# A change to a kernel

A Trainium2 kernel in raw Bass. Each change is traced through the code before it is run; then its result is given, and at the end why.

## The inputs

From the reference program:

~~~python
kernel_name = 'mk_adj_preln_d2_adj_r2_659172'
_drawn_inputs = setup_inputs
def setup_inputs(seed: int=0):
    np.random.seed(seed)
    _w = jnp.asarray
    def _rec_inputs():
        import jax
        import jax.numpy as jnp
        _gk = jax.random.key(seed)
        x = -0.0005207 + 1.001 * jax.random.normal(jax.random.fold_in(_gk, 1), (8192, 128), jnp.float32)
        _a = jax.random.bernoulli(jax.random.fold_in(_gk, 2), 0.00195312, (8192, 8192))
        _a = jnp.logical_or(_a, jnp.swapaxes(_a, -1, -2))
        _a = jnp.logical_or(_a, jnp.eye(8192, dtype=bool))
        _af = _a.astype(jnp.float32)
        adj = _af
        return (x, adj)
    x, adj = _rec_inputs()
    def _L0_gnn_setup():
        import jax, jax.numpy as jnp
        import numpy as np
        N = 4096
        D = 128
        ALPHA = 0.2
        NEG_INF = -9000000000000000.0
        key = jax.random.key(seed)
        k1, k2, k3, k4, k5, k6 = jax.random.split(key, 6)
        inputs = jax.random.normal(k1, (N, D), dtype=jnp.float32)
        adj = (jax.random.uniform(k2, (N, N)) < 32.0 / N).astype(jnp.float32)
        adj = jnp.maximum(adj, jnp.eye(N, dtype=jnp.float32))
        cmt_weight = jax.random.uniform(k3, (N, 1), dtype=jnp.float32)
        W = jax.random.normal(k4, (D, D), dtype=jnp.float32) * (1.0 / np.sqrt(D))
        a1 = jax.random.normal(k5, (D, 1), dtype=jnp.float32) * 0.1
        a2 = jax.random.normal(k6, (D, 1), dtype=jnp.float32) * 0.1
        return {'inputs': inputs, 'adj': adj, 'cmt_weight': cmt_weight, 'W': W, 'a1': a1, 'a2': a2}
    _L0_gnn_all = _L0_gnn_setup()
    _L0_gnn_in = {k: v for k, v in _L0_gnn_all.items() if k in ('cmt_weight', 'W', 'a1', 'a2')}
    del _L0_gnn_all
    def _L1_gnn_setup():
        import jax, jax.numpy as jnp
        import numpy as np
        N = 10000
        D = 128
        F = 128
        K = F // 8
        key = jax.random.key(seed)
        k1, k2, k3, k4, k5 = jax.random.split(key, 5)
        h = jax.random.normal(k1, (N, D), dtype=jnp.float32)
        adj = jax.random.uniform(k2, (N, N), dtype=jnp.float32)
        W1 = jax.random.normal(k3, (D, K), dtype=jnp.float32) * 0.05
        W2 = jax.random.normal(k4, (K, D, F), dtype=jnp.float32) * 0.05
        b = jax.random.normal(k5, (K, F), dtype=jnp.float32) * 0.05
        return {'h': h, 'adj': adj, 'W1': W1, 'W2': W2, 'b': b}
    _L1_gnn_all = _L1_gnn_setup()
    _L1_gnn_in = {k: v for k, v in _L1_gnn_all.items() if k in ('W1', 'W2', 'b')}
    del _L1_gnn_all
    return {'x': x, 'adj': adj, 'L0_gnn_cmt_weight': _L0_gnn_in['cmt_weight'], 'L0_gnn_W': _L0_gnn_in['W'], 'L0_gnn_a1': _L0_gnn_in['a1'], 'L0_gnn_a2': _L0_gnn_in['a2'], 'L1_gnn_W1': _L1_gnn_in['W1'], 'L1_gnn_W2': _L1_gnn_in['W2'], 'L1_gnn_b': _L1_gnn_in['b']}
def setup_inputs(seed=0):
    import zlib
    import numpy as np
    out = dict(_drawn_inputs(seed))
    spreads = {}
    factors = {'L0_gnn_a1': 6.427, 'L1_gnn_b': 6.357}
    for name, (base, spread) in spreads.items():
        noise = np.random.default_rng([zlib.crc32(name.encode()), seed]).standard_normal(out[name].shape)
        drawn = base * np.exp(spread * noise) if base else spread * noise
        out[name] = jnp.asarray(drawn.astype(out[name].dtype))
    for name, factor in factors.items():
        out[name] = (out[name] * factor).astype(out[name].dtype)
    return out
~~~

## The kernel

This version passes the check below. Parts that the changes do not touch are left out, as marked.

~~~python
from contextlib import ExitStack
import concourse.bass as bass
from concourse import mybir
FP32 = mybir.dt.float32
BF16 = mybir.dt.bfloat16
FP32R = mybir.dt.float32r
U8 = mybir.dt.uint8
U16 = mybir.dt.uint16
ALU = mybir.AluOpType
ACT = mybir.ActivationFunctionType
AX = mybir.AxisListType
EPS = 1e-5
SLOPE = 0.2
EDGE = 64.0
def build(nc, x, adj, W, a1, a2, W1, W2, b, out):
    N, D = x.shape
# ... lines 17 to 21 left out
    NT = NB * T
    C = T // 2
    HB = 512
# ... lines 25 to 27 left out
    SQ = 32
    A = P // SQ
    COLS = BLK // A
# ... lines 31 to 34 left out
    assert GR == COLS and IT * 2 * A == N // GR
    def group(ib, c):
        return ib // 2 * (2 * A) + ib % 2 + 2 * c
# ... lines 38 to 43 left out
    with ctx:
# ... lines 45 to 48 left out
        def sem(name):
            return ctx.enter_context(nc.semaphore(name))
        adj_sb = sb("adj_sb", [P, A, HT * BLK])
# ... lines 52 to 61 left out
        small = sb("small", [P, HB + D])
# ... lines 63 to 67 left out
        ones = sb("ones", [P, P])
# ... lines 69 to 81 left out
        bcol = sb("bcol", [P, NT])
        qcol = sb("qcol", [P, NT])
        zcol = sb("zcol", [P, NT])
        ext = sb("ext", [P, 2])
        ext2 = sb("ext2", [2, 1])
        extd = sb("extd", [2, 2])
        gmm = sb("gmm", [P, 2])
        shifts = sb("shifts", [P, 3])
        hsum = sb("hsum", [P, 2 * NB])
        hsum1 = sb("hsum1", [P, 1])
        whsum = sb("whsum", [P, D])
        den = sb("den", [P, T])
        empty = sb("empty", [P, T])
        rden = sb("rden", [P, T])
        whx = wh_mask[:, 0:NT * (D + 2)].rearrange("p (n f) -> p n f", f=D + 2)
        wh = whx[:, :, 0:D]
        fcol = whx[:, :, D:D + 2]
        w_sb = wx_sb[:, 0:D]
        wa = wx_sb[:, D:D + 2]
        m8 = wh_mask[:, NT * (D + 2):].bitcast(U8).rearrange("p (s c x) -> p s c x", s=2, c=A)
        m8_squares = wh_mask[:, NT * (D + 2):].rearrange("p (h c t s y) -> p h c t y s", h=2, c=A, t=T, s=SQ)
        mt_squares = mt[:, :, :, :].rearrange("p s c n -> p (s c n)").bitcast(FP32)\
            .rearrange("p (h y t c r) -> p h c t y r", h=2, y=2, t=T, c=A)
        mtb = mt[:, :, :, :].rearrange("p s c n -> p (s c n)").bitcast(U8)\
            .rearrange("p (s c n b) -> p s c n b", s=2, c=2, b=4)
        tr_sb = small[:, 0:D]
        hrep = small[:, D:2 * D]
        zT = small[0:NT, 2 * D:3 * D]
        f1rep = small[:, HB:HB + D]
        b_sb = small[0:K, D:2 * D]
        w1T = small[0:K, 3 * D:4 * D]
        xn8 = p_sb[:, 0:2, :].rearrange("p s (t f) -> p s t f", f=D)
        hT4 = zb[:, :, :].rearrange("p s (g n) -> p s g n", g=2)
        zrow = p_sb[:, 2, :]
        ut_flat = ut[:, :, :].rearrange("p t f -> p (t f)")
        def rows_of(i):
            if i == 0:
                return xt[:, :, :]
            if i < 5:
                return spare[:, i - 1, :].rearrange("p (t f) -> p t f", f=D)
            if i < 7:
                return prod[:, T * (i - 5):T * (i - 4), :]
            return ut_flat[:, 0:T * D].rearrange("p (t f) -> p t f", f=D)
        stat8 = p_sb[:, 3, 0:NT * 6].rearrange("p (t s) -> p t s", s=6)
        mv8 = p_sb[:, 3, NT * 6:NT * 8].rearrange("p (t s) -> p t s", s=2)
        std8 = p_sb[:, 3, NT * 8:NT * 9]
        rstd8 = p_sb[:, 3, NT * 9:NT * 10]
        adj_halves = adj_sb[:, :, :].rearrange("p c (t h n) -> p c t h n", t=T, h=2)
        masks = adj_sb[:, :, :].rearrange("p s n -> p (s n)").bitcast(U8)\
            .rearrange("p (s i c n b) -> p s i c n b", s=4, i=2, c=2, b=4)
        masks_w = adj_sb[:, :, :].rearrange("p s n -> p (s n)").bitcast(U16)\
# ... lines 133 to 136 left out
        mt_ps = [bank("mt_ps0"), bank("mt_ps1")]
# ... lines 138 to 140 left out
        h_ps = bank("h_ps")
        zbf = zb[:, :, :].rearrange("p s n -> p (s n)")
        acc_ps = [*mt_ps, *ot_ps[0:2]]
        y_ps = [*hw_ps, u_ps, h_ps]
        ROW = D + 1
        GROUPS = [(0, 3), (3, 6), (6, 8)]
        NODE = h_ps[:, D:D + K]
        BIAS = h_ps[:, D + K:D + K + D]
        par_in = sem("par_in")
        par1_in = sem("par1_in")
        w2_in = sem("w2_in")
        x_in = [sem(f"x_in{i}") for i in range(NB)]
        consts = sem("consts")
        setup_pe = sem("setup_pe")
        setup_act = sem("setup_act")
        setup_dve = sem("setup_dve")
        stats8 = sem("stats8")
        mv8_done = sem("mv8_done")
        std8_done = sem("std8_done")
        rstd8_done = sem("rstd8_done")
        xn8_done = sem("xn8_done")
        xnT_done = sem("xnT_done")
        hT_done = sem("hT_done")
        wh_done = sem("wh_done")
        wh_copied = sem("wh_copied")
        wh_scaled = sem("wh_scaled")
        xn8_pool = sem("xn8_pool")
# ... lines 168 to 173 stand in the diff
        adj_in = [sem(f"adj_in{c}") for c in range(A)]
        adj_cast = [[sem(f"adj_cast{h}{c}") for c in range(A)] for h in range(2)]
        squared = sem("squared")
        mt_stored = [sem("mt_stored0"), sem("mt_stored1")]
        p_ready = sem("p_ready")
        p_used = [sem(f"p_used{r}") for r in range(4)]
        ot_copied = sem("ot_copied")
        ot_done = sem("ot_done")
        den_step = sem("den_step")
        den_read = sem("den_read")
        xt_in = sem("xt_in")
        u_read = sem("u_read")
        x1_step = sem("x1_step")
        mv_done = sem("mv_done")
        std_done = sem("std_done")
        rstd_done = sem("rstd_done")
        xn_done = sem("xn_done")
        hps_done = sem("hps_done")
        h_done = sem("h_done")
        node_done = sem("node_done")
        node_copied = sem("node_copied")
# ... lines 195 to 228 left out
        first_act = act_count(True, NT, 0)
        def ends_block(jg):
            return isinstance(jg, int) and jg == IT - 1
        def attention_loop(eng, turn, start_block=None, end_block=None, alone=False, loads=False):
            def one_block(ib, finish, last):
                if start_block:
                    start_block(ib, last)
                if alone or not finish:
                    turn(ib * IT, ib, 0, finish, False)
                ahead = 2 if loads and not finish else 1 if alone or not finish else 0
                behind = IT - 2 if loads and last else IT - 1
                if ahead == 2:
                    turn(ib * IT + 1, ib, 1, finish, False)
                with eng.Fori(ahead, behind) as jg:
                    turn(ib * IT + jg, ib, jg, finish, False)
                if behind == IT - 2:
                    turn(ib * IT + behind, ib, behind, finish, False)
                turn(ib * IT + IT - 1, ib, IT - 1, finish, last)
                if end_block:
                    end_block(ib)
            one_block(0, False, False)
# ... lines 250 to 260 stand in the diff
        def load_xt(eng, pb):
            eng.wait_ge(mv_done, T * pb + 1)
            for c in range(A):
                eng.dma_start(xt[c * SQ:(c + 1) * SQ, :, :], x_v[bass.ds(group(pb, c), 1)]
                              .rearrange("g r t f -> (g r) t f")).then_inc(xt_in, 16)
        @block.sync
        def _(sp):
# ... lines 268 to 277 stand in the diff
                    load_quadrants(sp, ib, jg, c, (0, 1))
                    if rows and c == 2:
                        load_xt(sp, ib - 1)
            def turns(ib, first, rows=False):
                for jg in range(first, IT):
                    turn(ib * IT + jg, ib, jg, rows and jg == 1)
            turns(0, 1)
            sp.dma_start(wcat[:, 0:K * D].rearrange("c (k f) -> c k f", f=D),
                         W2.rearrange("k c f -> c k f")).then_inc(w2_in, 16)
            turns(1, 0)
            with sp.Fori(0, NB - 2) as before:
                turns(before + 2, 0, True)
            for c in range(A):
                sp.wait_ge(adj_cast[1][c], NB * IT)
            for p in range(2):
                sp.wait_ge(mt_stored[p], 16 * 2 * IT)
            def load_messages(s):
                o = ORDER[s]
                sp.dma_start(msgs[:, o * T:(o + 1) * T, :, :].rearrange("p n c f -> p (n c f)").bitcast(FP32),
                             msg_d[:, o * T:(o + 1) * T, :].rearrange("p n f -> p (n f)").bitcast(FP32))\
                  .then_inc(msgs_in[s], 16)
            def load_masks(ii, s):
                q = s % 4
                if isinstance(ii, int) and s >= 4:
                    sp.wait_ge(conv_dve, dve_count(True, (s - 3) * T - 1, 1))
                    sp.wait_ge(conv_act, act_count(True, (s - 3) * T - 1, 1))
                elif not isinstance(ii, int):
                    sp.wait_ge(conv_dve, first_dve + (ii - 1) * NT + (s - 3) * T)
                    sp.sem_inc(past_sp, 1)
                    done = act_count(True, (s + 5) * T - 1, 1) if s < 4 else first_act + (s - 3) * T
                    sp.wait_ge(conv_act, (ii - 1) * NT + done)
                    sp.sem_inc(past_sp, 1)
                sp.dma_start(masks_w[:, q, :, :],
                             maskT_d[ORDER[s], bass.ds(2 * ii, 2), :, :].rearrange("i p w -> p i w"))\
                  .then_inc(masks_in[q], 16)
            def load_kept(ii):
                sp.wait_ge(out_ready, ii * 4 + 4)
                sp.dma_start(keeps[:, :, :], keep_d[:, bass.ds(2 * T * ii, 2 * T), :]).then_inc(keeps_in, 16)
            for s in range(4):
                load_masks(0, s)
            sp.wait_ge(squared, A * NB * NB)
            sp.wait_ge(kept, (ORDER[0] + 1) * T + 2)
            load_messages(0)
            for p in range(2):
                sp.wait_ge(mt_stored[p], 16 * NB * IT)
            for r in range(4):
                sp.wait_ge(p_used[r], 4 * NB * IT)
            for s in range(1, NB - 1):
                sp.wait_ge(kept, (ORDER[s] + 1) * T + 2)
                load_messages(s)
            for s in range(4, NB):
                load_masks(0, s)
            load_kept(0)
            with sp.Fori(0, NB // 2 - 1) as before:
                for s in range(NB):
                    load_masks(before + 1, s)
                sp.wait_ge(kept, NT + 2)
                load_kept(before + 1)
        @block.gpsimd
        def _(pool):
            pool.sem_inc(prod_read, 1)
            pool.sem_inc(kept, 1)
            pool.memset(zeros16[:, :], 0.0).then_inc(consts, 1)
            pool.memset(eps[:, :], EPS).then_inc(consts, 1)
            pool.dma_start(w_sb[:, :], W).then_inc(par_in, 16)
            pool.dma_start(a12[:, 0:1], a1).then_inc(par_in, 16)
            pool.dma_start(a12[:, 1:2], a2).then_inc(par_in, 16)
            pool.memset(ident[:, :], 0.0).then_inc(consts, 1)
            pool.wait_ge(consts, 3)
            pool.affine_select(out=ident[:, :], in_=ident[:, :], compare_op=ALU.not_equal, fill=1.0, base=0,
                               pattern=[[-1, P]], channel_multiplier=1).then_inc(consts, 1)
# ... lines 349 to 354 stand in the diff
            def norm(i):
                pool.wait_ge(rstd8_done, i + 1)
                if i >= 2:
                    pool.wait_ge(xnT_done, 2 * (i - 1))
                for t in range(HT, T):
                    n = T * i + t
                    ins = pool.tensor_scalar(xn8[:, i % 2, t, :], rows_of(i)[:, t, :], mv8[:, n, 0:1], rstd8[:, n:n + 1],
                                             ALU.subtract, ALU.mult)
                ins.then_inc(xn8_pool, 1)
            norm(0)
            pool.wait_ge(setup_act, 2)
# ... lines 366 to 371 stand in the diff
                pool.wait_ge(msg_out[p], 16 * count)
                pool.wait_ge(keep_out[p], 16 * count)
                pool.sem_inc(kept, 1)
            def fold(m):
                for r, n in enumerate((8, 4, 2)):
                    if r:
                        pool.wait_ge(fold_step, 3 * m + r)
                    pool.tensor_tensor(prod[:, 0:n, :], prod[:, 0:n, :], prod[:, n:2 * n, :], ALU.add)\
                        .then_inc(fold_step, 1)
                pool.wait_ge(fold_step, 3 * m + 3)
                pool.tensor_tensor(msg32[:, :], prod[:, 0, :], prod[:, 1, :], ALU.add).then_inc(prod_read, 1)
            def finish_tile(p, u, m):
                confirm(1 - p, u + 1)
                for g in range(2):
                    pool.wait_ge(hw_scaled[g], 2 * m + 3)
                fold(m)
                high, low = msg[:, p, 0:D], msg[:, p, D:2 * D]
                pool.wait_ge(prod_read, m + 2)
                pool.sem_inc(past_pool, 1)
                pool.tensor_copy(high, msg32[:, :]).then_inc(cut_step, 1)
                pool.wait_ge(cut_step, 2 * m + 1)
                pool.tensor_tensor(low, msg32[:, :], high.bitcast(FP32), ALU.subtract).then_inc(cut_step, 1)
                pool.wait_ge(cut_step, 2 * m + 2)
                pool.sem_inc(past_pool, 1)
# ... lines 396 to 399 left out
                pool.sem_inc(past_pool, 1)
# ... lines 401 to 406 left out
            def start_block(ib, last):
                if not last:
                    if not (isinstance(ib, int) and ib == 0):
# ... lines 410 to 412 left out
            def finish_block(ib):
                with pool.Fori(0, IT) as jg:
                    for p in range(2):
                        u = ib * IT + jg
# ... lines 417 to 426 left out
            pool.wait_ge(squared, A * NB * NB)
            for mi in range(T):
# ... lines 429 to 431 left out
                else:
                    pool.wait_ge(keep_out[1 - p], 16 * (u + 1))
                    pool.sem_inc(kept, 1)
# ... lines 435 to 439 left out
                pool.wait_ge(cut_step, 2 * m + 1)
                pool.tensor_tensor(msgs[:, m, 1, :], msg32[:, :], msgs[:, m, 0, :].bitcast(FP32), ALU.subtract)\
                    .then_inc(cut_step, 1)
                pool.wait_ge(node_copied, 2 * m + 3)
                pool.wait_ge(xn_done, m + 1)
                pool.dma_start(keep_d[:, m:m + 1, :], keep[:, p:p + 1, :]).then_inc(keep_out[p], 16)
            pool.wait_ge(keep_out[1], 16 * (IT * NB + 1))
            pool.sem_inc(kept, 1)
        @block.scalar
        def _(act):
            for i in range(2):
                load_x(act, i, (2, 3))
            act.sem_inc(node_copied, 1)
            act.sem_inc(hw_scaled[0], 1)
            act.sem_inc(hw_scaled[1], 1)
            act.wait_ge(consts, 2)
            act.activation(std[:, :], eps[:, :], ACT.Sqrt)
            load_quadrants(act, 0, 0, 0, (2, 3))
            act.sem_inc(out_stored, 128)
            def deviation(i):
# ... lines 460 to 467 stand in the diff
                    if i == 2:
                        act.wait_ge(f1_done, g + 1)
                    act.activation(hT4[:, i % 2, g, :], mt_ps[g][:, :], ACT.Relu,
                                   accum_out=hsum[:, 2 * i + g:2 * i + g + 1]).then_inc(hT_done, 1)
            def take_wh(i):
                for g, (t0, t1) in enumerate(GROUPS):
                    act.wait_ge(wh_done, 3 * i + g + 1)
                    act.activation(whx[:, T * i + t0:T * i + t1, :].rearrange("p t f -> p (t f)"),
                                   ot_ps[g][:, 0:(t1 - t0) * (D + 2)], ACT.Copy).then_inc(wh_copied, 1)
            def load_upper(i, c):
                if isinstance(i, int) and i >= NB * IT:
                    return
                act.wait_ge(adj_cast[1][c], i)
                load_quadrants(act, i // IT, i % IT, c, (2, 3))
            def cast(c, h, count, squared_before):
                act.wait_ge(adj_in[c], 16 * A * count)
                act.wait_ge(squared, squared_before)
                act.activation(m8[:, h, c, :].rearrange("p (t n) -> p t n", n=COLS), adj_halves[:, c, :, h, :],
                               ACT.Copy, scale=EDGE).then_inc(adj_cast[h][c], 1)
            deviation(0)
            load_quadrants(act, 0, 0, 1, (2, 3))
            act.wait_ge(setup_pe, 1)
# ... lines 490 to 497 stand in the diff
                if i + 1 < NB:
# ... lines 499 to 510 stand in the diff
            for h in range(2):
# ... lines 512 to 528 stand in the diff
            def relu_h(m):
                act.wait_ge(hps_done, m + 2)
                act.activation(hT[:, :], h_ps[:, 0:D], ACT.Relu).then_inc(h_done, 1)
            def finish_tile(k, p, u, m, t, pb, cast_ahead=None, relu_done=False):
                if k == 1:
                    act.wait_ge(mv_done, m + 2)
                    act.activation(std[:, :], mv[:, 1:2], ACT.Sqrt, bias=eps[:, :]).then_inc(std_done, 1)
                if k == 2:
                    if cast_ahead:
                        cast_ahead()
                if k == 2:
                    if not relu_done:
                        relu_h(m)
                    act.wait_ge(node_done, m + 1)
                    act.activation(node[:, :], NODE, ACT.Copy).then_inc(node_copied, 1)
                    act.wait_ge(kept, m + 1)
                    act.activation(keep[:, p, D:2 * D], BIAS, ACT.Copy).then_inc(node_copied, 1)
                    act.wait_ge(node_copied, 2 * m + 3)
                    act.wait_ge(prod_read, m + 1)
                if k >= 2:
                    for g in ((0, 1) if k == 2 else (2, 3)):
                        act.wait_ge(hw_done, 4 * m + g + 1)
                        for j in range(4):
                            head = 4 * g + j
                            ins = act.activation(prod[:, head, :], hw_ps[g % 2][:, j * D:(j + 1) * D], ACT.Copy,
                                                 scale=node[:, head:head + 1])
                        ins.then_inc(hw_scaled[g % 2], 1)
            def copy_sums(ib):
                if not (isinstance(ib, int) and ib == 0):
                    act.wait_ge(u_read, T * ib)
                    act.wait_ge(den_read, ib)
                for h, (t0, t1) in enumerate(GROUPS):
# ... lines 561 to 564 left out
                    act.activation(ut[:, t0:t1, :].rearrange("p t f -> p (t f)"),
                                   ot_ps[h][:, 0:(t1 - t0) * ROW], ACT.Copy).then_inc(ot_copied, 1)
            def convert(ii, first, t):
                s, r = t // T, t % 2
                for ib in range(2):
                    if not on_dve(first, t, ib):
# ... lines 571 to 573 left out
                        act.activation(mask32[:, r, ib, :], masks[:, s % 4, ib, t % T // 4, :, t % 4], ACT.Copy)\
                           .then_inc(conv_act, 1)
            def turn(i, ib, jg, finish, last):
                for p in range(2):
                    n = 2 * i + p
                    ends = ends_block(jg) and p == 1
                    sums_wait = ends and not finish
                    for k in range(C):
# ... lines 582 to 585 left out
                        if k == 0:
                            act.wait_ge(squared, A * n + A)
                            act.dma_start(maskT_d[bass.ds(2 * jg + p, 1), bass.ds(ib, 1), :, :]
# ... lines 589 to 598 left out
                        ahead = None if last else lambda: cast(2 * p + 1, 0, i + 2, 2 * A * i + 2 * p + 2)
                        if finish:
                            u = i - IT
                            finish_tile(k, p, u, 2 * u + p, 2 * jg + p, ib - 1, ahead)
                        elif k == 2 and ahead:
                            ahead()
                        if k < 2 and not last:
                            cast(2 * p, k, i + 2, A * (2 * i + k) + 2 * p + 1)
                        if k == (3 if sums_wait else 2) and not last:
                            cast(2 * p + 1, 1, i + 2, A * (2 * i + 1) + 2 * p + 2)
            attention_loop(act, turn, loads=True)
            def take_bank(ii, ib):
                act.wait_ge(conv_used[1][ib], (ii + 1) * (NT // 2))
                act.wait_ge(y_turned, 4 * ii + 4)
                act.activation(yT[:, 2 * ib * HB:(2 * ib + 1) * HB], acc_ps[2 * ib][:, :], ACT.Copy, scale=1.0 / EDGE)\
                   .then_inc(y_act, 1)
            def store_out(ii, h):
                act.wait_ge(out_ready, 4 * ii + 2 * h + 6)
                for c in range(A):
                    act.dma_start(out_v[bass.ds(ii * 2 * A + 2 * c + h, 1)].rearrange("g r t f -> (g r) t f"),
# ... lines 619 to 648 left out
            act.wait_ge(out_stored, 16 * A * NB + 128)
        @block.tensor
        def _(pe):
            pe.sem_inc(hps_done, 1)
            pe.sem_inc(y_turned, 4)
# ... lines 654 to 661 left out
            pe.transpose(u_ps[:, 0:D], w_sb[:, :], ident[:, :]).then_inc(setup_pe, 1)
            pe.wait_ge(setup_act, 1)
            pe.matmul(h_ps[:, 0:2], tr_sb[:, :], a12[:, :], start=True, stop=True).then_inc(setup_pe, 1)
            def turn_x(i, g):
# ... lines 666 to 668 left out
                for j in range(4):
                    ins = pe.transpose(mt_ps[g][:, j * D:(j + 1) * D], xn8[:, i % 2, 4 * g + j, :], ident[:, :])
# ... lines 671 to 681 left out
            for g in range(2):
                turn_x(0, g)
            pe.wait_ge(setup_act, 2)
            idle_run(4, h_ps)
            for i in range(NB):
                if i + 1 < NB:
                    for g in range(2):
                        turn_x(i + 1, g)
                project(i)
                if i == 0:
                    pe.wait_ge(f1rep_done, 1)
                    for g in range(2):
                        pe.matmul(hw_ps[g][:, :], f1rep, hT4[:, 0, g, :], start=True, stop=True).then_inc(f1_done, 1)
                elif i < NB - 1:
                    idle_run(4, h_ps)
            pe.wait_ge(hT_done, 2 * NB)
            pe.wait_ge(par1_in, 32)
            pe.transpose(mt_ps[1][0:K, 0:D], wcat[:, K * D:K * D + K], ident[:, :]).then_inc(setup_pe, 1)
            idle_run(6, mt_ps[0])
            pe.wait_ge(setup_dve, 4)
            pe.transpose(h_ps[0:2, 0:P], ext[:, :], ident[:, :]).then_inc(setup_pe, 1)
# ... lines 703 to 715 stand in the diff
                    pe.wait_ge(h_done, m + 1)
                    pe.matmul(h_ps[:, D:D + K + D], hT[:, :], wcat[:, K * D:], start=True, stop=True)\
                      .then_inc(node_done, 1)
                if k >= 2:
                    for g in ((0, 1) if k == 2 else (2, 3)):
                        pe.wait_ge(hw_scaled[g % 2], 2 * m + g // 2 + 1)
                        pe.matmul(hw_ps[g % 2][:, :], hT[:, :], wcat[:, g * HB:(g + 1) * HB], start=True, stop=True)\
                          .then_inc(hw_done, 1)
            def finish_turn_h(m):
                pe.wait_ge(xn_done, m + 1)
                pe.wait_ge(node_copied, 2 * m + 1)
                pe.transpose(h_ps[:, 0:D], xn[:, :], ident[:, :]).then_inc(hps_done, 1)
            def half_turn(ib, jg, p, finish, last):
                i = ib * IT + jg
                n = 2 * i + p
                m = 2 * (i - IT) + p
                if not finish:
                    pe.wait_ge(wh_scaled, n + 2)
                    pe.sem_inc(past_pe, 1)
                for k in range(C):
                    for b_ in range(2):
                        r = 2 * (k % 2) + b_
                        pe.wait_ge(p_ready, 2 * (C * n + k) + b_ + 1)
                        begin = isinstance(jg, int) and jg == 0 and p == 0 and k == 0 and b_ == 0
                        end = ends_block(jg) and p == 1 and k == C - 1 and b_ == 1
                        rows = whx[:, bass.ds((2 * jg + p) * T + 2 * k + b_, 1), 0:ROW].rearrange("p t f -> p (t f)")
                        for h, (t0, t1) in enumerate(GROUPS):
                            if begin and finish:
                                pe.sem_inc(past_pe, 1)
                                pe.wait_ge(ot_copied, 3 * ib - 2 + h)
                                pe.sem_inc(past_pe, 1)
                            for t in range(t0, t1):
                                ins = pe.matmul(ot_ps[h][:, (t - t0) * ROW:(t - t0 + 1) * ROW],
                                                p_sb[:, r, t * P:(t + 1) * P], rows, start=begin and t == t0, stop=end and t == t1 - 1)
                            if end and h < 2:
                                ins.then_inc(ot_done, 1)
                        ins.then_inc(p_used[r], 1)
                        if finish and k == 2 and b_ == 0:
                            finish_turn_h(m)
                    if finish:
                        finish_tile(k, m, ib - 1)
            def blocks(ib, finish, last):
                half_turn(ib, 0, 0, finish, False)
                with pe.Fori(0, IT - 1) as jg:
                    half_turn(ib, jg, 1, finish, False)
                    half_turn(ib, jg + 1, 0, finish, False)
                half_turn(ib, IT - 1, 1, finish, last)
            blocks(0, False, False)
            pe.wait_ge(w2_in, 16)
            with pe.Fori(0, NB - 2) as before:
                blocks(before + 1, True, False)
            blocks(NB - 1, True, True)
            def turn_result(ii):
                pe.wait_ge(y_act, 2 * ii + 2)
                pe.wait_ge(y_dve, 2 * ii + 2)
                pe.wait_ge(out_ready, 4 * ii + 4)
                for g in range(4):
                    for j in range(4):
                        ins = pe.transpose(y_ps[g][:, j * P:(j + 1) * P],
                                           yT[:, (4 * g + j) * P:(4 * g + j + 1) * P], ident[:, :])
                    ins.then_inc(y_turned, 1)
            def gather(ii, first):
                for t in range(NT):
                    s, r = t // T, t % 2
                    if s == NB - 1:
                        pe.wait_ge(cut_step, 2 * t + 2)
                    elif t % T == 0:
                        pe.wait_ge(msgs_in[s], 16)
                    for ib in range(2):
                        if t == 0 and first and ib == 1:
                            pe.wait_ge(ot_copied, 3 * NB)
# ... lines 787 to 797 left out
                        pe.sem_inc(past_pe, 1)
# ... lines 799 to 820 left out
        def _(dve):
            dve.sem_inc(mv_done, 1)
            dve.sem_inc(out_ready, 4)
            def statistics(i):
                dve.wait_ge(x_in[i], 16 * A)
# ... lines 826 to 832 left out
            def norm(i):
                dve.wait_ge(std8_done, i + 1)
                dve.reciprocal(rstd8[:, T * i:T * (i + 1)], std8[:, T * i:T * (i + 1)]).then_inc(rstd8_done, 1)
                dve.wait_ge(rstd8_done, i + 1)
                if i >= 2:
                    dve.wait_ge(xnT_done, 2 * (i - 1))
                for t in range(HT):
                    n = T * i + t
                    ins = dve.tensor_scalar(xn8[:, i % 2, t, :], rows_of(i)[:, t, :], mv8[:, n, 0:1], rstd8[:, n:n + 1],
                                            ALU.subtract, ALU.mult)
                ins.then_inc(xn8_done, 1)
            statistics(0)
            norm(0)
            statistics(1)
            for i in range(1, NB):
                if i + 1 < NB:
                    statistics(i + 1)
                norm(i)
            def turn_squares(p, c):
                dve.transpose(mt_squares[:, p, c, :, :, :], m8_squares[:, p, c, :, :, :]).then_inc(squared, 1)
            def first_squares(c):
                dve.wait_ge(adj_cast[0][c], 1)
# ... lines 855 to 864 stand in the diff
            dve.sem_inc(setup_dve, 1)
            dve.tensor_reduce(ext[:, 0:1], fcol[:, :, 1], AX.X, ALU.max).then_inc(setup_dve, 1)
# ... lines 867 to 901 stand in the diff
                    dve.wait_ge(den_read, pb + 1)
                    dve.scalar_tensor_tensor(att[:, :], whsum[:, :], empty[:, bass.ds(t, 1)],
                                             ut[:, bass.ds(t, 1), 0:D].rearrange("p t f -> p (t f)"),
                                             ALU.mult, ALU.add).then_inc(u_read, 1)
                elif k == 1:
                    dve.wait_ge(u_read, m + 1)
                    dve.tensor_scalar(att[:, :], att[:, :], rden[:, bass.ds(t, 1)], 0.0, ALU.mult, ALU.max)\
                       .then_inc(x1_step, 1)
                    dve.wait_ge(x1_step, 3 * m + 1)
                    dve.wait_ge(xt_in, 16 * A * (pb + 1))
                    dve.wait_ge(kept, m + 1)
                    dve.tensor_tensor(x1, att[:, :], xt[:, bass.ds(t, 1), :].rearrange("p t f -> p (t f)"), ALU.add)\
                       .then_inc(x1_step, 1)
                    dve.wait_ge(x1_step, 3 * m + 2)
                    dve.bn_stats(stat[:, :], x1).then_inc(x1_step, 1)
                    dve.wait_ge(x1_step, 3 * m + 3)
                    dve.sem_inc(past_dve, 1)
                    dve.bn_aggr(mv[:, :], stat[:, :]).then_inc(mv_done, 1)
                elif k == 2:
                    dve.wait_ge(std_done, m + 1)
                    dve.reciprocal(rstd[:, :], std[:, :]).then_inc(rstd_done, 1)
                    dve.wait_ge(rstd_done, m + 1)
                    dve.wait_ge(hps_done, m + 1)
                    dve.tensor_scalar(xn[:, :], x1, mv[:, 0:1], rstd[:, :], ALU.subtract, ALU.mult)\
                       .then_inc(xn_done, 1)
            def weigh(n, i, ib, p, k, b_, tile):
                r = 2 * (k % 2) + b_
                dve.wait_ge(p_used[r], 4 * i + 2 * p + k // 2)
                dve.scalar_tensor_tensor(p_sb[:, r, :], zbf[:, bass.ds((ib % 2) * BLK, BLK)],
                                         qcol[:, bass.ds(tile + b_, 1)], mtb[:, p, k // 2, :, 2 * (k % 2) + b_],
                                         ALU.max, ALU.mult).then_inc(p_ready, 1)
            def turn(i, ib, jg, finish, last):
                for p in range(2):
                    n = 2 * i + p
                    u = i - IT
                    for k in range(C):
                        tile = (2 * jg + p) * T + 2 * k
                        if k == 0:
                            dve.wait_ge(squared, A * n + A)
                        weighed = p == 0 and k < 2 and isinstance(jg, int) and jg == 0
                        if not weighed:
                            weigh(n, i, ib, p, k, 0, tile)
                        if finish and k < 3:
                            finish_tile(k, p, u, 2 * u + p, 2 * jg + p, ib - 1)
                        if not weighed:
                            weigh(n, i, ib, p, k, 1, tile)
                        if not finish and k == 1 and not (ends_block(jg) and p == 1):
                            scale_rows(n + 1)
                        if not (last and p == 1):
                            dve.wait_ge(adj_cast[1 - p][k], i + 1 + p)
                            if k == 0 and not (isinstance(i, int) and i == 0 and p == 0):
                                dve.sem_inc(past_dve, 1)
                                dve.wait_ge(mt_stored[1 - p], 16 * (i + p))
                            turn_squares(1 - p, k)
            def start_weights(ib):
                if isinstance(ib, int) and ib == 0:
# ... lines 958 to 960 left out
                dve.wait_ge(squared, A * (NB * ib + 1))
# ... lines 962 to 973 left out
            def end_block(ib):
                if not (isinstance(ib, int) and ib == NB - 1):
# ... lines 976 to 982 left out
                dve.scalar_tensor_tensor(den[:, :], empty[:, :], float(N), ut[:, :, D], ALU.mult, ALU.add)\
# ... lines 984 to 988 left out
            def take_bank(ii, ib):
# ... lines 990 to 992 left out
                dve.tensor_scalar(yT[:, h * HB:(h + 1) * HB], acc_ps[h][:, :], 1.0 / EDGE, None, ALU.mult)\
                   .then_inc(y_dve, 1)
            def add_rows(ii, g):
# ... lines 996 to 1000 left out
                dve.tensor_tensor(rows, y_ps[g][:, :].rearrange("p (n f) -> p n f", f=D),
                                  keeps[:, 4 * g:4 * g + 4, D:2 * D], ALU.add).then_inc(y_step, 1)
                dve.wait_ge(y_step, 4 * ii + g + 1)
                dve.scalar_tensor_tensor(rows, rows, 0.0, keeps[:, 4 * g:4 * g + 4, 0:D], ALU.max, ALU.add)\
# ... lines 1005 to 1048 left out
~~~

## The check

Each version is built for the chip and then run in the instruction-level simulator with its race detector on. The run must end, and the outputs must be finite and agree with the reference within bounds. A version can fail by a data race, a semaphore race, a deadlock, NaN or inf, wrong values, a read of memory that it has not written, or a refusal by the build. The simulator fills memory that was never written with NaN and refuses most reads of bytes that still belong to an earlier tile.

## Change 1, to the kernel above

~~~diff
--- before.py
+++ after.py
@@ -168,6 +168,8 @@
         f1rep_done = sem("f1rep_done")
         f1_done = sem("f1_done")
         zrow_done = sem("zrow_done")
+        zcol_done = sem("zcol_done")
+        adj_soft = sem("adj_soft")
         z0_copied = sem("z0_copied")
         z_stored = sem("z_stored")
         zb_in = sem("zb_in")
@@ -250,11 +252,11 @@
             with eng.Fori(0, NB - 2) as before:
                 one_block(before + 1, True, False)
             one_block(NB - 1, True, True)
-        def load_quadrants(eng, ib, jg, c, quadrants):
+        def load_quadrants(eng, ib, jg, c, quadrants, landed=None):
             for a in quadrants:
                 eng.dma_start(adj_sb[a * SQ:(a + 1) * SQ, c, :].rearrange("r (t n) -> r t n", n=2 * COLS),
                               adj_v[bass.ds(group(ib, c), 1), :, :, bass.ds(jg * 2 * BLK + a * 2 * COLS, 2 * COLS)]
-                              .rearrange("g r t n -> (g r) t n")).then_inc(adj_in[c], 16)
+                              .rearrange("g r t n -> (g r) t n")).then_inc(landed or adj_in[c], 16)
         def load_x(eng, i, quadrants):
             for c in quadrants:
                 eng.dma_start(rows_of(i)[c * SQ:(c + 1) * SQ, :, :], x_v[group(i, c)]).then_inc(x_in[i], 16)
@@ -268,10 +270,12 @@
             sp.sem_inc(xt_in, 16 * A)
             for i in range(2):
                 load_x(sp, i, (0, 1))
+            for c in range(2, A):
+                sp.sem_inc(adj_in[c], 2 * 16)
             for i in range(2, NB):
                 load_x(sp, i, (0, 2, 1, 3))
-                if i >= 4:
-                    load_quadrants(sp, 0, 0, i - 4, (0, 1) if i < 6 else (0, 2, 1, 3))
+            for c in range(A):
+                load_quadrants(sp, 0, 0, c, (0, 1))
             def turn(i, ib, jg, rows=False):
                 for c in range(A):
                     sp.wait_ge(adj_cast[1][c], i)
@@ -349,6 +353,8 @@
             pool.memset(ones[:, :], 1.0).then_inc(consts, 1)
             pool.dma_start(b_sb[:, :], b).then_inc(par1_in, 16)
             pool.dma_start(wcat[:, K * D:K * D + K], W1).then_inc(par1_in, 16)
+            for c in range(2, A):
+                load_quadrants(pool, 0, 0, c, (2, 3), adj_soft)
             pool.wait_ge(consts, 5)
             for r, stored in enumerate((msg_out[1], keep_out[1])):
                 pool.dma_start(credit_d[r:r + 1, :], ones[0:1, :]).then_inc(stored, 16)
@@ -366,6 +372,12 @@
             pool.tensor_scalar(f1rep, ones[:, :], wa[:, 0:1], None, ALU.mult).then_inc(f1rep_done, 1)
             for i in range(1, NB):
                 norm(i)
+            pool.wait_ge(setup_dve, 12)
+            pool.tensor_scalar(zcol[:, :], fcol[:, :, 0], gmm[:, 0:1], shifts[:, 2:3], ALU.add, ALU.min)\
+                .then_inc(zcol_done, 1)
+            pool.wait_ge(zcol_done, 1)
+            pool.wait_ge(setup_act, 4)
+            pool.tensor_copy(whx[:, :, D], bcol[:, :]).then_inc(wh_scaled, 1)
             for stored in (msg_out[1], keep_out[1]):
                 pool.wait_ge(stored, 16)
             def confirm(p, count):
@@ -460,8 +472,8 @@
                 act.wait_ge(mv8_done, i + 1)
                 act.activation(std8[:, T * i:T * (i + 1)], mv8[:, T * i:T * (i + 1), 1], ACT.Sqrt, bias=eps[:, :])\
                    .then_inc(std8_done, 1)
-            def relu_x(i):
-                for g in range(2):
+            def relu_x(i, halves=(0, 1)):
+                for g in halves:
                     act.wait_ge(xnT_done, 2 * i + g + 1)
                     if i >= 2:
                         act.wait_ge(wh_done, 3 * (i - 2) + 2 + g)
@@ -490,8 +502,9 @@
             act.activation(tr_sb[:, :], u_ps[:, 0:D], ACT.Copy).then_inc(setup_act, 1)
             act.wait_ge(setup_pe, 2)
             act.activation(wa[:, :], h_ps[:, 0:2], ACT.Copy).then_inc(setup_act, 1)
+            relu_x(0, (0,))
             deviation(1)
-            relu_x(0)
+            relu_x(0, (1,))
             for i in range(NB):
                 if i + 2 < NB:
                     deviation(i + 2)
@@ -499,12 +512,13 @@
                     relu_x(i + 1)
                 take_wh(i)
                 if i == NB - 2:
-                    cast(0, 0, 1, 0)
+                    cast(0, 1, 1, 0)
+            act.wait_ge(adj_soft, 2 * 2 * 16)
             cast(3, 0, 1, 0)
             act.activation(std[:, :], eps[:, :], ACT.Exp)
             act.wait_ge(setup_pe, 3)
             act.activation(w1T, mt_ps[1][0:K, 0:D], ACT.Copy).then_inc(setup_act, 1)
-            act.wait_ge(setup_dve, 10)
+            act.wait_ge(setup_dve, 12)
             act.activation(bcol[:, :], fcol[:, :, 1], ACT.Exp, bias=shifts[:, 0:1]).then_inc(setup_act, 1)
             act.activation(qcol[:, :], fcol[:, :, 1], ACT.Exp, bias=shifts[:, 1:2], scale=SLOPE - 1.0)\
                .then_inc(setup_act, 1)
@@ -512,17 +526,18 @@
                 act.wait_ge(zrow_done, h + 1)
                 act.activation(zbf[:, h * HB:(h + 1) * HB], zrow[:, h * HB:(h + 1) * HB], ACT.Exp, scale=1.0 - SLOPE)\
                    .then_inc(z0_copied, 1)
-            act.wait_ge(setup_dve, 11)
+            act.wait_ge(zcol_done, 1)
             act.activation(zcol[:, :], zcol[:, :], ACT.Exp, scale=1.0 - SLOPE).then_inc(setup_act, 1)
             for c in range(A):
-                cast(c, 1, 1, 0)
+                if c:
+                    cast(c, 1, 1, 0)
                 if c < 3:
                     load_upper(1, c)
             act.activation(std[:, :], eps[:, :], ACT.Sqrt)
             act.wait_ge(setup_pe, 5)
             act.activation(wcat[:, K * D + K:], mt_ps[1][:, D:2 * D], ACT.Copy).then_inc(setup_act, 1)
             act.wait_ge(setup_pe, 8)
-            act.activation(whsum[:, :], h_ps[:, 0:D], ACT.Copy).then_inc(setup_act, 1)
+            act.activation(whsum[:, :], mt_ps[1][:, 2 * D:3 * D], ACT.Copy).then_inc(setup_act, 1)
             act.activation(zT[:, :], h_ps[0:NT, D:D + P], ACT.Copy).then_inc(setup_act, 1)
             act.wait_ge(setup_act, 9)
             act.dma_start(zrow_d, zT[:, :]).then_inc(z_stored, 16)
@@ -703,13 +718,12 @@
             pe.wait_ge(setup_act, 3)
             pe.matmul(mt_ps[1][:, D:2 * D], w1T, b_sb[:, :], start=True, stop=True).then_inc(setup_pe, 1)
             idle_run(2, mt_ps[0])
-            pe.wait_ge(setup_dve, 6)
+            pe.wait_ge(setup_dve, 8)
             pe.matmul(h_ps[:, HB // 2:HB // 2 + 2], ones[0:2, :], extd[:, :], start=True, stop=True)\
               .then_inc(setup_pe, 1)
+            pe.matmul(mt_ps[1][:, 2 * D:3 * D], hrep[:, :], w_sb[:, :], start=True, stop=True).then_inc(setup_pe, 1)
             idle_run(6, mt_ps[0])
             pe.wait_ge(setup_act, 6)
-            pe.wait_ge(setup_dve, 13)
-            pe.matmul(h_ps[:, 0:D], hrep[:, :], w_sb[:, :], start=True, stop=True).then_inc(setup_pe, 1)
             pe.transpose(h_ps[0:NT, D:D + P], zcol[:, :], ident[:, :]).then_inc(setup_pe, 1)
             def finish_tile(k, m, pb):
                 if k == 2:
@@ -855,10 +869,11 @@
                 turn_squares(0, c)
             def first_cast(c):
                 dve.wait_ge(adj_in[c], 16 * A)
+                if c >= 2:
+                    dve.wait_ge(adj_soft, 2 * 2 * 16)
                 dve.tensor_scalar(m8[:, 0, c, :].rearrange("p (t n) -> p t n", n=COLS), adj_halves[:, c, :, 0, :],
                                   EDGE, None, ALU.mult).then_inc(adj_cast[0][c], 1)
-            first_squares(0)
-            for c in (1, 2):
+            for c in range(3):
                 first_cast(c)
                 first_squares(c)
             dve.wait_ge(wh_copied, 3 * NB)
@@ -867,35 +882,31 @@
             dve.tensor_reduce(ext[:, 1:2], fcol[:, :, 1], AX.X, ALU.min).then_inc(setup_dve, 1)
             dve.wait_ge(setup_dve, 3)
             dve.tensor_scalar(ext[:, 1:2], ext[:, 1:2], -1.0, None, ALU.mult).then_inc(setup_dve, 1)
+            dve.tensor_reduce(hsum1[:, :], hsum[:, :], AX.X, ALU.add).then_inc(setup_dve, 1)
+            dve.wait_ge(setup_dve, 5)
+            dve.tensor_scalar(hrep[:, :], ones[:, :], hsum1[:, :], None, ALU.mult).then_inc(setup_dve, 1)
             dve.wait_ge(setup_pe, 4)
             dve.tensor_reduce(ext2[:, :], h_ps[0:2, 0:P], AX.X, ALU.max).then_inc(setup_dve, 1)
-            dve.wait_ge(setup_dve, 5)
+            dve.wait_ge(setup_dve, 7)
             dve.tensor_scalar(extd[:, :], ident[0:2, 0:2], ext2[:, 0:1], None, ALU.mult).then_inc(setup_dve, 1)
+            first_squares(3)
             dve.wait_ge(setup_pe, 6)
             dve.tensor_copy(gmm[:, :], h_ps[:, HB // 2:HB // 2 + 2]).then_inc(setup_dve, 1)
-            dve.wait_ge(setup_dve, 7)
+            dve.wait_ge(setup_dve, 9)
             dve.tensor_scalar(shifts[:, 0:1], gmm[:, 0:1], -1.0, None, ALU.mult).then_inc(setup_dve, 1)
             dve.tensor_scalar(shifts[:, 1:2], gmm[:, 0:1], 1.0 - SLOPE, None, ALU.mult).then_inc(setup_dve, 1)
             dve.tensor_tensor(shifts[:, 2:3], gmm[:, 0:1], gmm[:, 1:2], ALU.add).then_inc(setup_dve, 1)
-            dve.wait_ge(setup_dve, 10)
+            dve.wait_ge(setup_dve, 12)
             for h in range(2):
                 dve.wait_ge(f1_done, h + 1)
                 dve.tensor_scalar(zrow[:, h * HB:(h + 1) * HB], hw_ps[h][:, :], gmm[:, 0:1], shifts[:, 2:3],
                                   ALU.add, ALU.min).then_inc(zrow_done, 1)
-            dve.tensor_scalar(zcol[:, :], fcol[:, :, 0], gmm[:, 0:1], shifts[:, 2:3], ALU.add, ALU.min)\
-               .then_inc(setup_dve, 1)
             def scale_rows(n):
                 rows = wh[:, bass.ds(n * T, T), :]
                 dve.tensor_tensor(rows, rows, bcol[:, bass.ds(n * T, T)].unsqueeze(2).to_broadcast([P, T, D]),
                                   ALU.mult).then_inc(wh_scaled, 1)
-            dve.wait_ge(setup_dve, 11)
             dve.wait_ge(setup_act, 4)
-            dve.tensor_copy(whx[:, :, D], bcol[:, :]).then_inc(wh_scaled, 1)
             scale_rows(0)
-            dve.tensor_reduce(hsum1[:, :], hsum[:, :], AX.X, ALU.add).then_inc(setup_dve, 1)
-            dve.wait_ge(setup_dve, 12)
-            dve.tensor_scalar(hrep[:, :], ones[:, :], hsum1[:, :], None, ALU.mult).then_inc(setup_dve, 1)
-            first_squares(3)
             def finish_tile(k, p, u, m, t, pb):
                 x1 = keep[:, p, 0:D]
                 if k == 0:
~~~

### Trace

1. Hunks in order.
- Semaphores `zcol_done` and `adj_soft` are added.
- `load_quadrants` gains `landed`.
- SP adds 32 to `adj_in[2]` and `adj_in[3]`, then loads quadrants 0,1 of every `c` after all x rows.
- Pool loads quadrants 2,3 of `c` = 2,3 into `adj_sb`, counted on `adj_soft`.
- Pool takes over `zcol` and the `whx[:, :, D]` copy (`wh_scaled`).
- `relu_x` is split into halves.
- ACT casts `(0, 1)` early instead of `(0, 0)`, waits `adj_soft`, and its `setup_dve` threshold becomes 12. It waits `zcol_done`, and reads `whsum` from `mt_ps[1][:, 2D:3D]`.
- PE moves the `hrep` matmul into `mt_ps[1]`, after `setup_dve` 8.
- DVE adds `first_cast(0)`, moves `hsum1`/`hrep` ahead of `ext2`, moves `first_squares(3)` after `extd`, and drops `zcol` and the column copy.

2. Do the adjacency counts close? For `c` = 0,1, SP gives 2×16 and ACT gives 2×16, so 64 = `16 * A`. For `c` = 2,3, SP gives 32 by `sem_inc` plus 2×16, again 64. `adj_soft` receives four DMAs, 64 = `2 * 2 * 16`, waited by DVE in `first_cast(2)` and by ACT before `cast(3, 0, 1, 0)`. Both amounts can only be reached with every DMA landed, so the first reads of slots 2 and 3 are covered.

3. Renumbering of `setup_dve`: `sem_inc` 1, max 2, min 3, negate 4, `hsum1` 5, `hrep` 6, `ext2` 7, `extd` 8, `gmm` 9, shifts 10 to 12. The waits 5, 7, 9, 12 on DVE, 8 on PE, and 12 on ACT and Pool match. `setup_pe`: W transpose 1, `wa` 2, `w1T` 3, `ext` 4, bias matmul 5, `gmm` 6, `hrep` matmul 7, `zcol` transpose 8. ACT's wait for 8 before `whsum` covers matmul 7. `setup_act` 6 is still the `Exp` of `zcol`. No cycle shows: Pool needs `setup_dve` 12 and `setup_act` 4, and neither needs Pool's new `zcol` or column copy.

4. Moved write of `hrep`: do its bytes belong to anything else at that time? `hrep = small[:, D:2 * D]` and `b_sb = small[0:K, D:2 * D]`. They are the same columns on the first K partitions. Pool fills `b_sb` with `pool.dma_start(b_sb[:, :], b)`, and PE reads it in `pe.matmul(mt_ps[1][:, D:2 * D], w1T, b_sb[:, :], ...)`, which is `setup_pe` 5.

5. In the old order, `hrep` came after DVE's `dve.wait_ge(setup_pe, 6)`, so matmul 5 had finished with `b_sb`. The new write sits before even `dve.wait_ge(setup_pe, 4)`. Its own waits are `dve.wait_ge(wh_copied, 3 * NB)`, `setup_dve` 3 and `setup_dve` 5, plus earlier DVE work.

6. Could any of those imply matmul 5? PE reaches it only after `pe.wait_ge(setup_dve, 4)`, the `ext` transpose, and `pe.wait_ge(setup_act, 3)`, the third being ACT's `w1T` copy. None feeds back to DVE before `hrep`. At `setup_dve` 4, PE may start its transpose while DVE runs `hsum1` and `hrep`. Nothing orders DVE's write of `small[0:K, D:2D]` against PE's read of `b_sb`. If DVE goes first, the bias product uses `hsum1` values instead of `b`. This is a data race on printed lines.

7. Early `cast(0, 1, 1, 0)`: does it still imply that half 0 of slot 0 has been read? SP's `turn` for `i` = 1 waits only `sp.wait_ge(adj_cast[1][c], i)` and then reloads quadrants 0,1 of `adj_sb[:, 0, :]`, both halves. Formerly ACT cast `(0, 0)` before `(0, 1)`. Now half 0 is read by DVE's `first_cast(0)`, and ACT's cast waits only `adj_in[0]` and `squared` 0. `relu_x(7)` ties ACT to DVE's `norm(7)`, which precedes `first_cast(0)` but does not include it. SP's DMA may therefore write partitions 0 to 63 under DVE's read: a second unordered pair. For `c` = 1,2, ACT's wait for `setup_dve` 12 closes the same question.

8. `mt_ps[1]` now takes matmul 7 at columns 2D to 3D, right behind matmul 6. ACT's bias copy reads columns D to 2D of that bank after `pe.wait`-side count 5 and after `zcol_done`; through `gmm` that chain covers `setup_pe` 6 only, not 7. The Trainium skill's PSUM page says a TensorE write and a ScalarE read on one bank and quadrant collide even at disjoint columns. Matmul 7 has no completion wait before that copy, so this is a third unordered pair.

9. `wh_scaled` now has two producers. PE waits `n + 2`, which is 2 for `n` = 0. DVE's `scale_rows(0)` and `scale_rows(1)` can both increment: the second runs at `k == 1` of the first half turn, after `weigh`, with `p_used` thresholds of 0 there. No printed line makes it wait for Pool's `whx[:, :, D]` copy, though `start_weights` is partly left out. The threshold could then be met without the copy, a possible semaphore race later in the run.

10. Pool's operands are legal: `fcol`, `gmm`, `shifts`, `bcol` and `zcol` are in SBUF, and `zcol_done` separates the read of column D from its overwrite.

11. Weighing: steps 6, 7 and 8 are missing orderings on shared bytes or a shared bank, present on every schedule as absent edges and met in the set-up. The semaphore fault of step 9 comes later. Wrong bias values could follow from step 6, but the detector should name the unordered access first. The forecast is a failure by data race, most plainly `hrep` over `b_sb`.

Verdict before the run: it fails with a data race (chance of passing: 4 in 100).

### Result

The version failed with a data race.

~~~text
RaceCondition: Single-core race (core 0)
WRITE(adj_sb) without proper synchronization with prior op READ(adj_sb) which is DVE instruction #169, but this WRITE is only synchronized with DVE instructions through #168. The current op is SDMA packets on HWDGE queue of SP (qSPDynamicHW) engines 0,1,2,3,4,5,6,7,8,9,10,11,12,13,14,15 (#36 on engine 0).
Prior Instruction I-7429 : DVE TensorScalarPtr wait:S[adj_in0]>=64 out=[dt.uint8@wh_mask_set+33280:[[49664, 128], [1, 2048]]] in=[dt.float32@adj_sb_set:[[16384, 128], [512, 8], [1, 256]], 64] op0=AluOpType.mult reverse0=False op1=AluOpType.bypass reverse1=False apply_transpose=False is_tensor_scalar_addr=False is_scalar_tensor_tensor=False is_tensor_tensor_scan=False negate_second_output=False  update:S[adj_cast00]++1
Current Instruction I-94 :  SP DMACopy wait:S[adj_cast10]>=1 out=[dt.float32@adj_sb_set:[[16384, 32], [512, 8], [1, 512]]] in=[dt.float32@in_adj_dram_set+2048:[[8192, 256], [1, 1], [1, 512]]] queue=qSPDynamicHW mode=Copy oob_is_err=True cce_op=AluOpType.bypass single_packet=False ant_dge_precooked=False  update:S[adj_in0]+=16
~~~

## Trying a fix

Step 7 found it: DVE #169 is `first_cast(0)`, and current I-94 is SP's reload of quadrant 0 or 1, released by `adj_cast10` >= 1 alone. Waiting in ACT before its early cast restores the order. The missing orders of steps 6, 8 and 9 are also mended.

~~~diff
--- before.py
+++ after.py
@@ -513,4 +513,5 @@
                 take_wh(i)
                 if i == NB - 2:
+                    act.wait_ge(adj_cast[0][0], 1)
                     cast(0, 1, 1, 0)
             act.wait_ge(adj_soft, 2 * 2 * 16)
@@ -535,5 +536,5 @@
                     load_upper(1, c)
             act.activation(std[:, :], eps[:, :], ACT.Sqrt)
-            act.wait_ge(setup_pe, 5)
+            act.wait_ge(setup_pe, 7)
             act.activation(wcat[:, K * D + K:], mt_ps[1][:, D:2 * D], ACT.Copy).then_inc(setup_act, 1)
             act.wait_ge(setup_pe, 8)
@@ -885,4 +886,5 @@
             dve.tensor_reduce(hsum1[:, :], hsum[:, :], AX.X, ALU.add).then_inc(setup_dve, 1)
             dve.wait_ge(setup_dve, 5)
+            dve.wait_ge(setup_pe, 5)
             dve.tensor_scalar(hrep[:, :], ones[:, :], hsum1[:, :], None, ALU.mult).then_inc(setup_dve, 1)
             dve.wait_ge(setup_pe, 4)
@@ -907,4 +909,5 @@
                                   ALU.mult).then_inc(wh_scaled, 1)
             dve.wait_ge(setup_act, 4)
+            dve.wait_ge(wh_scaled, 1)
             scale_rows(0)
             def finish_tile(k, p, u, m, t, pb):
~~~

ACT's increment of `adj_cast[1][0]` now follows DVE's read. `hrep` follows matmul 5, the bias copy follows matmul 7, and `scale_rows(0)` follows Pool's column copy, so `wh_scaled` 2 counts both. No cycle shows: matmul 5 needs only `setup_dve` 4, matmul 7 only 8, and Pool's copy needs 12 and `setup_act` 4, all supplied earlier. No count changes. The remaining risk is an alias or wait in left-out lines; passing is likely. Chance of passing: 85 in 100.

The patched version passed the check.

The run confirms that the four waits together remove the reported race and bring in no deadlock; the patched version was not run on a chip. No run tested one wait alone, so those for steps 6, 8 and 9 are not proven needed. The try's "matmul 5 needs only `setup_dve` 4" is short: PE also waits there for `setup_act` 3, ACT's `w1T` copy. That copy now stands behind ACT's new wait for `adj_cast[0][0]`, which `first_cast(0)` gives before DVE comes to `hrep`, so there is still no cycle. The patch cures the fault. It gives up the overlap of ACT's early cast with DVE's; SP could wait for `adj_cast[0][0]` instead.

## Why change 1 failed

A reload must be ordered after every read of the slot by another engine than the one that issues it, by a wait of its own or through a chain of waits. The rule is in the code and the message. Before the change ACT ran `cast(0, 0, 1, 0)` and then the cast of half 1, so one count covered both reads. A chip can be harmed too, since no semaphore holds the DMA behind the DVE read; no run shows how often.

The trace in hindsight. The forecast of a data race was right, and step 7 found the reported pair.

Step 11, "most plainly `hrep` over `b_sb`", misranks: the message names `adj_sb`, and on DVE `first_cast(0)` precedes the `hrep` write.

Step 9, "after `weigh`, with `p_used` thresholds of 0 there": in that turn `weighed` is true for `k` < 2, so `turn` itself makes no `weigh` call before `scale_rows(1)`, which is still reachable. Any weighing ahead of it would have to come from `start_weights`, which is partly left out, so whether step 9's missing order is real rests on lines that are not printed.

Neither run tests steps 6, 8 and 9 alone: the first stopped at the `adj_sb` pair, and the patched version mends all of them at once.

To carry over. When one of several reads of a buffer moves to another engine, check every reload of that buffer: a semaphore that covered all the reads through one engine's order now covers the moved read only if some wait orders that read before the increment, as ACT's wait for `setup_dve` 12 does for `c` = 1 and 2.
